# A change to a kernel

A Trainium2 kernel in raw Bass. Each change is traced through the code before it is run; then its result is given, and at the end why.

## The inputs

The reference program's inputs, by name, type and shape:

~~~text
x: float32 [625, 768]
src: int32 [20625]
dst: int32 [20625]
L0_gnn_W: float32 [768, 768]
L0_gnn_b: float32 [768]
L0_ffn_norm1_w: float32 [768]
L0_ffn_norm3_w: float32 [768]
L0_ffn_gate_w: float32 [8, 768]
L0_ffn_w1: float32 [8, 1024, 768]
L0_ffn_b1: float32 [8, 1024]
L0_ffn_w2: float32 [8, 768, 1024]
L0_ffn_b2: float32 [8, 768]
L0_ffn_w3: float32 [8, 1024, 768]
L0_ffn_b3: float32 [8, 1024]
L0_ffn_fc1_w: float32 [2048, 768]
L0_ffn_fc1_b: float32 [2048]
L0_ffn_fc2_w: float32 [768, 2048]
L0_ffn_fc2_b: float32 [768]
L1_gnn_W_fc: float32 [64, 64]
L1_gnn_attn_l: float32 [12, 64]
L1_gnn_attn_r: float32 [12, 64]
L1_gnn_W_res: float32 [64, 64]
L1_ffn_norm_w: float32 [768]
L1_ffn_router_w: float32 [8, 768]
L1_ffn_gate_w: float32 [8, 1536, 768]
L1_ffn_up_w: float32 [8, 1536, 768]
L1_ffn_down_w: float32 [8, 768, 1536]
~~~

## The kernel

This version passes the check below. Parts that the changes do not touch are left out, as marked.

~~~python
import concourse.bass as bass
from concourse import mybir
from contextlib import ExitStack
import struct
F32 = mybir.dt.float32
F16 = mybir.dt.float16
BF16 = mybir.dt.bfloat16
I32 = mybir.dt.int32
ALU = mybir.AluOpType
ACT = mybir.ActivationFunctionType
AX = mybir.AxisListType
T, D, H = 625, 768, 12
HD = D // H
# ... lines 14 to 16 left out
P, NT = 125, 5
# ... lines 18 to 28 left out
NPMAX = NE + (2 * T - NE) // B
NTAB = NPMAX + 1
NS = IS // 128
SPLIT = ((0, 3), (3, 5))
MIXED = (0, 3, 6, 9, 11, 12)
PARTS = (0, 4 * HD, 8 * HD, 11 * HD, D)
RING = 4
WS = 64.0
ROOT = 8.0 ** 0.5
# ... lines 38 to 51 left out
class Phase:
    def __init__(self, sem, name, ic, bias, before):
        self.ic, self.bias, self.n, self.base = ic, bias, B, before
        self.wide = 3 * D
        self.cols = self.wide + (2 if bias else 0)
# ... lines 57 to 74 left out
def bass_gnn_moe_stack(nc, x, src, dst, gnn_w, vecs, gate0, gate1, units0, units_s, units1,
                       bias_out, w_heads, attn_lr, out):
    ctx = ExitStack()
    with ctx:
        def sb(name, shape, dt=F32):
            return ctx.enter_context(nc.sbuf_tensor(name, shape, dt))
        def sem(name):
            return ctx.enter_context(nc.semaphore(name))
        x_slots = nc.dram_tensor("x_slots", [(NTAB + 1) * B, D], F32, kind="Internal").ap()
        y_slots = nc.dram_tensor("y_slots", [(NPMAX + 1) * B, D], F32, kind="Internal").ap()
        steep_d = nc.dram_tensor("steep_d", [3, T], F32, kind="Internal").ap()
# ... lines 86 to 88 left out
        big = sb("big", [128, 7500])
        ext = sb("ext", [128, 6500])
        logs = sb("logs", [P, NT, T])
        mask = sb("mask", [P, NT, T], BF16)
# ... lines 93 to 95 left out
        ident = sb("ident", [128, 128])
# ... lines 97 to 128 left out
        cols = sb("cols", [P, 12, NT])
        a12 = sb("a12", [P, 2, NT, H])
        branch = sb("branch", [P, 2, NT, H])
        region = lambda t, a, n: t[:, a:a + n]
        tD = region(big, 0, KC * T).rearrange("p (c n) -> p c n", c=KC)
        CT = big[0:P, 3750:3750 + NT * T].rearrange("p (t n) -> p t n", t=NT)
        CTD = big[0:PD, 3750:3750 + NT * T].rearrange("p (t n) -> p t n", t=NT)
        absent = z[:, :, :].rearrange("p t d -> p (t d)")[:, 0:NT * T].rearrange("p (t n) -> p t n", t=NT)
        CTh = wl[0:P, :, :].rearrange("p a n -> p (a n)")[:, 2400:2400 + NT * T].rearrange("p (t n) -> p t n", t=NT)
        CTl = wl[0:P, :, :].rearrange("p a n -> p (a n)")[:, 5600:5600 + NT * T].rearrange("p (t n) -> p t n", t=NT)
# ... lines 139 to 142 left out
        xsh = region(big, 0, KC * T // 2).bitcast(F16).rearrange("p (c n) -> p c n", c=KC)
        xsl = region(big, KC * T // 2, KC * T // 2).bitcast(F16).rearrange("p (c n) -> p c n", c=KC)
        junk = [big[0:P, (t * D if t < 4 else 6700):(t * D if t < 4 else 6700) + D] for t in range(NT)]
        yT = region(big, 0, KC * B).rearrange("p (c n) -> p c n", c=KC)
        yrows = region(big, KC * B, 2 * D).rearrange("p (t d) -> p t d", t=2)
        xrows = region(big, 3750, 2 * D).rearrange("p (t d) -> p t d", t=2)
        xTh = region(big, 5286, KC * B // 2).bitcast(F16).rearrange("p (c n) -> p c n", c=KC)
        xTl = region(big, 5814, KC * B // 2).bitcast(F16).rearrange("p (c n) -> p c n", c=KC)
        hh = region(big, 6342, 3 * P).bitcast(F16).rearrange("p (s n) -> p s n", s=2)
        hl = region(big, 6717, 3 * P).bitcast(F16).rearrange("p (s n) -> p s n", s=2)
        bsm = region(big, 7092, 8).rearrange("p (s n) -> p s n", s=RING)
        turned0 = big[0:HALF0 + NE + 1, 3750:3750 + D]
        turned1 = big[0:HALF1, 3750 + D:3750 + 2 * D]
        pick1 = big[0:HALF1, 2592:2592 + T].rearrange("p (t n) -> p t n", t=NT)
        pick0 = ext[0:HALF0 + NE + 1, 5470:5470 + T].rearrange("p (t n) -> p t n", t=NT)
        place0 = big[0:P, 3217:3217 + NT * (HALF0 + NE + 1)].rearrange("p (t n) -> p t n", t=NT)
        place1 = ext[0:P, 6095:6095 + NT * HALF1].rearrange("p (t n) -> p t n", t=NT)
        tbuf = region(big, 7100, 2 * B).rearrange("p (s n) -> p s n", s=2)
        sbuf = region(ext, 4720, 6 * P).rearrange("p (s n) -> p s n", s=2)
        logs16 = logs[:, :, :].rearrange("p t n -> p (t n)").bitcast(F16)
        mask16 = mask[:, :, :].rearrange("p t n -> p (t n)").bitcast(F16)
        rowh = logs16[:, 0:NT * D].rearrange("p (t d) -> p t d", t=NT)
        rowl = [logs16[:, (NT + t) * D:(NT + t + 1) * D] if t < 3 else mask16[:, (t - 3) * D:(t - 2) * D]
                for t in range(NT)]
        place = mask16[:, 2 * D:2 * D + NT * B].rearrange("p (t n) -> p t n", t=NT)
        wg = region(ext, 0, KC * D).rearrange("p (c n) -> p c n", c=KC)
        vst = [(wh if t < 4 else wl)[0:P, :, :].rearrange("p a n -> p (a n)")
               [:, (t % 4) * H * 192:(t % 4 + 1) * H * 192].rearrange("p (h c e) -> p h c e", h=H, c=3)
# ... lines 171 to 181 stand in the diff
        hot = wl32[:, 0:EU * (TP + TH) // 2].bitcast(F16).rearrange("p (s n) -> p s n", s=EU)
        hot2 = wl32[:, 0:EU * (TP + TH) // 2].rearrange("p (s n) -> p s n", s=EU)
        low_v = wl32[0:PD, 2400:2400 + NT * TH].rearrange("p (t n) -> p t n", t=NT)
        high_r = wh32[0:PD, 0:NT * TH].rearrange("p (t n) -> p t n", t=NT)
        high_v = wh32[0:PD, 1600:1600 + NT * TH].rearrange("p (t n) -> p t n", t=NT)
        prob = raw32[:, 0:NT * T].rearrange("p (s n) -> p s n", s=NT)
        weight = raw32[:, 0:3 * T].rearrange("p (s n) -> p s n", s=3)
        weightT = raw32[:, 3 * T:7 * T].rearrange("p (s n) -> p s n", s=4)
        steep = ext[:, 0:3 * T].rearrange("p (s n) -> p s n", s=3)
        power = wl32[0:P, 0:4 * T].rearrange("p (s n) -> p s n", s=4)
        wcols = wl32[:, 2500:2500 + KC * 132].rearrange("p (c n) -> p c n", c=KC)
        wpair = wl32[:, 3292:3548].rearrange("p (m n) -> p m n", m=2)
        wpairT = wl32[:, 3548:3676]
        attn = raw32[0:2 * H, 7 * T:7 * T + 128]
        attnT = wl32[:, 3676:3700]
        pick = ext[0:H, 2000:2000 + H * P].rearrange("p (h n) -> p h n", h=H)
        values = wh32[0:P, 0:NT * H * (HD + 1)].rearrange("p (t h e) -> p t h e", t=NT, h=H)
        a1T = big[0:H, 3750:4375]
        masked = big[0:P, 4375:4375 + 2 * T].rearrange("p (s n) -> p s n", s=2)
        shiftT = big[0:2 * NT, 5625:5625 + 3 * P].rearrange("p (s n) -> p s n", s=3)
        headT = big[0:HD + 1, 6000:6000 + T]
        headn = big[0:P, 6625:6625 + 2 * NT * HD].rearrange("p (s t e) -> p s t e", s=2, t=NT)
        rows = [[(z, xf)[k][:, t, :] for k in range(2)] for t in range(NT)]
        raw = [raw01[:, 0, :], raw01[:, 1, :], region(ext, 0, 3 * D + 2), region(ext, 2400, 3 * D + 2)]
        iota16 = sb("iota16", [P, TP], F16)
        ps = ctx.enter_context(nc.psum_tensor("ps", [128, 8 * BANK], F32))
        def bank(b, n=1):
            return ps[:, b * BANK:(b + n) * BANK]
        def tiles5(two_banks, parts):
            return two_banks[0:parts, 0:NT * 128].rearrange("p (t n) -> p t n", t=NT)[:, :, 0:P]
        a_row = ps[0:P, 0:T]
        flat_row = ps[0:P, 3 * BANK - 2 * P:3 * BANK - 2 * P + T]
        sumsT = bank(4, 2)[0:HD + 1, 0:T]
        sums = bank(6)[0:P, 0:NT * (HD + 1)].rearrange("p (t e) -> p t e", t=NT)
        shift_ps = bank(7)[0:2 * NT, 0:P]
        def all_heads(t):
            return xw[:, t, :].rearrange("p (h e) -> p h e", h=H)
        def count_banks(g):
            at = (g + 1) % 2 * 4
            b = bank(at, 4)[0:PD, :].rearrange("p (t n) -> p t n", t=4)
            return b[:, :, 0:TH], b[:, 0:2, TH:TH + TQ]
        def score_bank(n, n0=0, n1=T):
            return bank(2 * (n % 2), 2)[0:P, n0:n1]
        def key_blocks(n):
# ... lines 226 to 233 stand in the diff
            return bank((0, 2, 4)[t % 3], 2)[:, 0:KC * 128].rearrange("p (c n) -> p c n", c=KC)[:, :, 0:P]
        def z0_turned(c):
            at = (4 * BANK) + c % 3 * NT * 128
            return ps[:, at:at + NT * 128].rearrange("p (t n) -> p t n", t=NT)[:, :, 0:P]
        def degree_rows():
            return bank(6, 2)[0:P, 0:NT * 128].rearrange("p (t n) -> p t n", t=NT)
        def counts_back(i):
            return bank(6 + i % 2).bitcast(F16)[0:P, 0:NT * 128].rearrange("p (t n) -> p t n", t=NT)[:, :, 0:P]
        def node_sum(t):
            return bank((4, 0, 2, 4, 0)[t], 2)[0:P, 0:D]
        def aggregated(i, n0, n1):
            return bank((i + 1) % 2 * 2, 2)[0:P, n0:n1]
        def residual_bank(t):
            return bank((6, 4, 6, 4, 4)[t], 2)[0:P, 0:D]
        def z_turned(t):
# ... lines 249 to 279 left out
        s_part = sem("s_part")
        s_tp = sem("s_tp")
        s_hmm = sem("s_hmm")
        s_nh = sem("s_node_high")
        s_nl = sem("s_node_low")
        s_deg = sem("s_deg")
        s_agg = sem("s_agg")
        s_aggv = sem("s_aggv")
        s_vh = sem("s_vh")
        s_vl = sem("s_vl")
        s_sides = sem("s_sides")
        s_sidev = sem("s_sidev")
        s_sidea = sem("s_sidea")
        s_wT = sem("s_wT")
        s_wTv = sem("s_wTv")
# ... lines 295 to 302 stand in the diff
        s_s = sem("s_s")
        s_mx = sem("s_mx")
        s_exp = sem("s_exp")
        s_rd = sem("s_rd")
        s_lg = sem("s_lg")
        s_lge = sem("s_lge")
        s_xrow = sem("s_xrow")
        s_xt = sem("s_xt")
        s_xh = sem("s_xh")
        s_xl = sem("s_xl")
        s_split = sem("s_split")
        s_rest = sem("s_rest")
        s_place = sem("s_place")
        s_tab = sem("s_tab")
        s_shv = sem("s_shv")
# ... lines 318 to 380 left out
        def ffn_sync(sp, ph):
# ... lines 382 to 384 left out
            def load(i, e, u):
# ... lines 386 to 391 left out
                sp.dma_start(raw[u % RING][:, 0:ph.cols], unit).then_inc(ph.raw[u % RING], 16)
# ... lines 393 to 432 left out
        def scalar_steps(act, ph):
            half = ph.n // 2
            def high(i, u):
                unit_loaded(act, ph, i, u)
                act.wait_ge(ph.down, ph.base + i * ph.ic + u + 1)
                if ph.bias:
                    col = raw[u % RING][:, ph.wide:ph.wide + 2]
                    nc.scalar.activation(bsm[:, u % RING, 0:1], col[:, 0:1], ACT.Copy)
                    nc.scalar.activation(bsm[:, u % RING, 1:2], col[:, 1:2], ACT.Copy, scale=WS)
                nc.scalar.activation(wh[:, u % RING, 0:ph.wide], raw[u % RING][:, 0:ph.wide], ACT.Copy,
                                     scale=WS).then_inc(ph.hi, 1)
            def x_high(i, k):
                act.wait_ge(ph.xt, i * 3 + k + 1)
                if ph.bias:
                    ins = nc.scalar.activation(xTh[:, 2 * k:2 * k + 2, 0:ph.n], x_bank(k, ph), ACT.Copy)
                else:
                    for c in range(2):
                        ins = nc.scalar.activation(xTh[:, 2 * k + c, 0:ph.n], x_bank(k, ph)[:, c, :], ACT.Copy,
# ... lines 451 to 462 left out
            def rows_out(i, r, last):
                act.wait_ge(ph.yt, i * 3 + r + 1)
                act.wait_ge(ph.yfree, i + 1)
                nc.scalar.activation(yrows.rearrange("p t d -> p (t d)")[0:half, r * BANK:(r + 1) * BANK],
                                     bank(Y_BANKS[r] if last else 3)[0:half, :], ACT.Copy).then_inc(ph.yr, 1)
            return high, x_high, gate, rows_out
        def ffn_scalar(act, ph, steps, at_last):
            high, x_high, gate, rows_out = steps
            layer = 0 if ph is ph_0 else 1
            def one_pass(i, last):
                for u in range(ph.ic):
# ... lines 474 to 488 left out
                    if u == ph.ic - 3 and last:
                        act.wait_ge(s_pickT, 2 * layer + 1)
                        nc.scalar.activation(pick0, tiles5(bank(6, 2), HALF0 + NE + 1), ACT.Copy).then_inc(s_pick, 1)
                    if u == ph.ic - 2 and last:
                        act.wait_ge(s_pickT, 2 * layer + 2)
                        nc.scalar.activation(pick1, tiles5(bank(6, 2), HALF1), ACT.Copy).then_inc(s_pick, 1)
                act.wait_ge(ph.down, ph.base + (i + 1) * ph.ic + RING)
                act.wait_ge(ph.yt, i * 3 + 3)
                nc.scalar.activation(yT[:, 0:4, :], y_bank(0, 2, ph), ACT.Copy,
# ... lines 498 to 502 left out
            nc.scalar.activation(turned0[0:HALF0, :], bank(4, 2)[0:HALF0, 0:D], ACT.Copy).then_inc(s_turn0, 1)
            act.wait_ge(ph.yt, at_last * 3 + 5)
            nc.scalar.activation(turned1, bank(6, 2)[0:HALF1, 0:D], ACT.Copy).then_inc(s_turn1, 1)
# ... lines 506 to 541 left out
        def ffn_vector(dve, ph, steps, at_last, step, adds):
# ... lines 543 to 569 left out
            def shares_split(layer):
                base_, rel, wsel, at, own = s8[:, 7, 0:1], rs[:, 0:2, :], rs[:, 3, :], rs[:, 2, :], cols[:, 0:2, :]
# ... lines 572 to 594 left out
        def tensor_steps(pe, ph):
            half = ph.n // 2
            def rows_transposed(k):
                for c in range(2):
                    for t in range(2):
                        ins = nc.tensor.transpose(
                            bank(X_BANKS[k])[:, c * 256 + t * half:c * 256 + (t + 1) * half],
                            xrows[0:half, t, (2 * k + c) * 128:(2 * k + c + 1) * 128], ident[0:half, 0:half])
# ... lines 603 to 636 left out
            def out_transposed(i, r, last):
# ... lines 638 to 641 left out
                for b in range(4):
                    t, c = divmod(4 * r + b, KC)
                    ins = nc.tensor.transpose(bank(Y_BANKS[r] if last else 3)[0:half, b * 128:(b + 1) * 128],
                                              yT[:, c, t * half:(t + 1) * half], ident[:, :])
                ins.then_inc(ph.yt, 1)
            return rows_transposed, up, down, out_transposed
        def ffn_tensor(pe, ph, steps, at_last):
# ... lines 649 to 676 left out
            def picks_transposed(half):
                of, n = ((place0, k0), (place1, HALF1))[half]
                for t in range(NT):
                    ins = nc.tensor.transpose(bank(6, 2)[0:n, t * 128:t * 128 + P], of[:, t, 0:n], ident[0:P, 0:P])
# ... lines 681 to 686 left out
            for b, a0, a1 in ((4, 0, HALF0), (6, HALF0, B)):
                for c in range(KC):
                    ins = nc.tensor.transpose(bank(b, 2)[0:a1 - a0, c * 128:(c + 1) * 128], yT[:, c, a0:a1], ident[:, :])
# ... lines 690 to 705 left out
        def _(sp):
# ... lines 707 to 720 left out
            sp.dma_start(x_slots.rearrange("(t p) d -> p t d", p=B // 2),
                         logs[0:B // 2, 0:2, :].rearrange("p t n -> p (t n)")[:, 0:D].unsqueeze(1).to_broadcast([B // 2, 2 * NTAB + 2, D])).then_inc(s_zero, 16)
            sp.dma_start(y_slots[NE * B:(NPMAX + 1) * B, :].rearrange("(t p) d -> p t d", p=B // 2),
                         logs[0:B // 2, 0:2, :].rearrange("p t n -> p (t n)")[:, 0:D].unsqueeze(1).to_broadcast([B // 2, 2 * (NPMAX + 1 - NE), D])).then_inc(s_zero, 16)
            sp.dma_start(y_slots[0:B, :].rearrange("(t p) d -> p t d", p=B // 2),
                         logs[0:B // 2, 0:2, :].rearrange("p t n -> p (t n)")[:, 0:D].unsqueeze(1).to_broadcast([B // 2, 2, D])).then_inc(s_zero, 16)
# ... lines 727 to 736 left out
            for q in range(2):
# ... lines 738 to 740 left out
                sp.dma_start(attn[:, 64 * q:64 * q + 64],
                             attn_lr.rearrange("a (h e) -> (a h) e", e=HD)).then_inc(s_wl, 16)
# ... lines 743 to 757 left out
        def _(pool):
# ... lines 759 to 770 left out
            nc.gpsimd.memset(ident[:, :], 0.0).then_inc(s_const, 1)
            nc.gpsimd.memset(ones[:, :], 1.0).then_inc(s_const, 1)
            pool.wait_ge(s_const, 5)
            nc.gpsimd.affine_select(out=ident[:, :], in_=ident[:, :], compare_op=ALU.not_equal, fill=1.0, base=0,
# ... lines 775 to 808 left out
                pool.wait_ge(s_joined, NT + 2 * t + 1)
                nc.gpsimd.tensor_tensor(xres[:, t, :], xres[:, t, :], z[:, t, :], ALU.add).then_inc(s_joined, 1)
            def rows_joined():
                for t in range(NT):
                    row_joined(t)
            pool.wait_ge(s_logs, 2)
            nc.gpsimd.tensor_tensor(logs[:, :, :], logs[:, :, :], absent, ALU.subtract).then_inc(s_logs, 1)
            def weight_low(n):
                pool.wait_ge(s_whi, n + 1)
                nc.gpsimd.tensor_tensor(pT[:, 1, n % (2 * NT), :, :], key_blocks(n), pT[:, 0, n % (2 * NT), :, :],
                                        ALU.subtract).then_inc(s_wlo, 1)
            def head_joined(h):
                pool.wait_ge(s_mfin, h + 1)
                at = z[:, :, h * HD:(h + 1) * HD]
                nc.gpsimd.tensor_tensor(at, at, outn, ALU.add).then_inc(s_madd, 1)
# ... lines 824 to 830 stand in the diff
            fence(pool, F_MHA)
            scatter(0, xf)
            pool.wait_ge(s_tab, 1)
            ffn_pool(pool, ph_0, last_pass(pool), lambda: None)
            gather()
            pool.wait_ge(s_turn0, 1)
            nc.gpsimd.memset(wcols[:, :, 128:132], 0.0).then_inc(s_fold, 1)
            nc.gpsimd.memset(wpair, 0.0).then_inc(s_fold, 1)
            def head_added(h):
                pool.wait_ge(s_gout, h + 1)
                at = z[:, :, h * HD:(h + 1) * HD]
                nc.gpsimd.tensor_tensor(at, at, headn[:, h % 2, :, :], ALU.add).then_inc(s_gadd, 1)
            for h in range(H):
                for t in range(NT):
                    pool.wait_ge(s_pow, h * NT + t + 1)
# ... lines 846 to 858 left out
        def _(act):
# ... lines 860 to 864 left out
            def squares(g, t):
                own = slice(PARTS[g], PARTS[g + 1])
                nc.scalar.activation(junk[t][:, own], z[:, t, own], ACT.Square,
                                     accum_out=st[:, t, g, 0:1]).then_inc(s_part, 1)
            def rows_high(half):
                act.wait_ge(s_tp, 3 * half + 3)
                for c in range(3 * half, 3 * half + 3):
                    nc.scalar.activation(xsh[:, c, :].rearrange("p (t n) -> p t n", t=NT), z0_turned(c), ACT.Copy)\
                        .then_inc(s_nh, 1)
            def node_high(t):
                act.wait_ge(s_hmm, t + 1)
                nc.scalar.activation(hth[:, t, :], node_sum(t), ACT.Copy, scale=rs[:, 3, t:t + 1]).then_inc(s_nh, 1)
            def upper_counts(g):
# ... lines 878 to 881 left out
                nc.scalar.activation(high_r[:, 0:4, :], main, ACT.Copy, scale=1.0 / FIELD,
                                     bias=ROUND).then_inc(s_high, 1)
                nc.scalar.activation(high_r[:, 4, :].rearrange("p (a n) -> p a n", a=2), tail, ACT.Copy,
                                     scale=1.0 / FIELD, bias=ROUND).then_inc(s_high, 1)
                act.wait_ge(s_high, 3 * g + 2)
                nc.scalar.activation(high_v[:, :, :], high_r[:, :, :], ACT.Copy, bias=-ROUND).then_inc(s_high, 1)
# ... lines 888 to 893 left out
            nc.scalar.activation(st[:, :, 1, 0], st[:, :, 0, 0], ACT.Copy, scale=-1.0 / D).then_inc(s_part, 1)
# ... lines 895 to 899 left out
            for c in range(KC):
                nc.scalar.activation(wgh[:, c, :], wg[:, c, :], ACT.Copy, scale=WS).then_inc(s_nh, 1)
# ... lines 902 to 917 left out
            nc.scalar.activation(CTh, CT, ACT.Copy).then_inc(s_nh, 1)
# ... lines 919 to 930 left out
            def heads_high(t, h0, h1):
                for s in (0, 2):
                    nc.scalar.activation(vst[t][:, h0:h1, s, :], all_heads(t)[:, h0:h1, :], ACT.Copy,
# ... lines 934 to 947 left out
                    heads_high(t, 0, 1)
            def side_out(h):
                act.wait_ge(s_sides, 2 * h + 2)
                nc.scalar.activation(sides[:, 1, h % 2, :].rearrange("p (t n) -> p t n", t=NT), side_bank(1), ACT.Copy).then_inc(s_sidea, 1)
            def weights(n):
                h, t = divmod(n, NT)
                act.wait_ge(s_mx, n + 1)
                if n >= 3:
                    act.wait_ge(s_wT, 2 * n - 4)
                if t == 0 and h >= 2:
                    act.wait_ge(s_mrec, h - 1)
                nc.scalar.activation(weight[0:P, n % 3, :], score_bank(n), ACT.Exp, bias=cols[:, h % 2, t:t + 1],
                                     accum_out=cols[:, 2 + h % 2, t:t + 1]).then_inc(s_exp, 1)
            def weight_high(n):
                act.wait_ge(s_wTv, 2 * n + 2)
# ... lines 963 to 973 stand in the diff
                h, t = divmod(n, NT)
                weights(n)
                if n == 0:
# ... lines 977 to 984 stand in the diff
                    side_out(h + 1)
                if h in (6, 10):
                    if t == 0:
                        act.wait_ge(s_madd, h - 2)
                    squares((h - 6) // 4, t)
            weight_high(H * NT - 1)
            act.wait_ge(s_madd, H - 1)
# ... lines 992 to 998 stand in the diff
                nc.scalar.activation(xsh[:, :, t * P:(t + 1) * P], turned_rows(t), ACT.Copy).then_inc(s_xh, 1)
            def chances(layer):
                act.wait_ge(s_lge, layer + 1)
                e9 = sm[:, 14:16].rearrange("p a t e -> p (a t e)")[:, 0:NT * (NE + 1)]
                nc.scalar.activation(e9, e9, ACT.Exp, scale=1.0 / WS).then_inc(s_sel, 1)
            def shared_high(j):
                act.wait_ge(ph_0.raw[j % RING], 16 * (j // RING) + 16)
                act.wait_ge(ph_0.down, j + 1)
                nc.scalar.activation(bsm[:, j % RING, 0:1], raw[j % RING][:, 2 * D:2 * D + 1], ACT.Copy)
                nc.scalar.activation(wh[:, j % RING, 0:2 * D], raw[j % RING][:, 0:2 * D], ACT.Copy,
                                     scale=WS).then_inc(ph_0.hi, 1)
            def shared_gate(j):
                n = (SPLIT[j // NS][1] - SPLIT[j // NS][0]) * P
                act.wait_ge(ph_0.up, j + 1)
                act.wait_ge(ph_0.hi, j + 1 + RING)
                nc.scalar.activation(sbuf[:, j % 2, 0:n], shared_up(j)[:, 0:n], ACT.Silu, bias=bsm[:, j % RING, 0:1],
                                     scale=1.0 / WS).then_inc(ph_0.silu, 1)
            def row_scaled(t):
                if t == 0:
                    act.wait_ge(s_var, count["sq"] + 1)
                nc.scalar.activation(xf[:, t, :], xf[:, t, :], ACT.Copy, scale=rs[:, 3, t:t + 1]).then_inc(s_xrow, 1)
# ... lines 1020 to 1057 left out
            nc.scalar.activation(pick, ident[0:H, 0:H].unsqueeze(2).to_broadcast([H, H, P]), ACT.Copy)
            act.wait_ge(s_wl, 16 * 6)
            nc.scalar.activation(wcols[:, :, 0:128], wpair[:, 0:1, :].to_broadcast([128, KC, 128]), ACT.Copy)
            def root_part(t0, t1):
                count["sq"] += 1
                act.wait_ge(s_var, count["sq"])
                nc.scalar.activation(rs[:, 1, t0:t1], rs[:, 0, t0:t1], ACT.Sqrt).then_inc(s_sq, 1)
            root_part(0, 4)
            act.wait_ge(s_fold, 3)
            nc.scalar.activation(wpairT, bank(6)[:, 0:128], ACT.Copy)
            nc.scalar.activation(wcol[:, :], bank(6)[:, 160:160 + KC], ACT.Copy)
            nc.scalar.activation(attnT, bank(6)[:, 128:128 + 2 * H], ACT.Copy).then_inc(s_fold, 1)
# ... lines 1070 to 1072 left out
            for q in range(2):
                ins = nc.scalar.activation(to[64 * q:64 * q + 64, q], folded[64 * q:64 * q + 64, q], ACT.Copy)
            ins.then_inc(s_fold, 1)
            for t in range(NT):
# ... lines 1077 to 1079 left out
                nc.scalar.activation(tD[:, :, t * P:(t + 1) * P], z_turned(t), ACT.Copy).then_inc(s_zTa, 1)
            def residual_out(t):
                act.wait_ge(s_res, t + 1)
                nc.scalar.activation(z[:, t, :], residual_bank(t), ACT.Copy).then_inc(s_fta, 1)
# ... lines 1084 to 1090 left out
            def shift_out(h):
# ... lines 1092 to 1095 left out
                nc.scalar.activation(shiftT[:, h % 3, :], shift_ps, ACT.Copy).then_inc(s_shTa, 1)
            def sums_out(h):
# ... lines 1098 to 1100 left out
                nc.scalar.activation(headT, sumsT, ACT.Copy).then_inc(s_sumT, 1)
            def head_out(h):
# ... lines 1103 to 1105 left out
                for t in range(NT):
                    ins = nc.scalar.activation(headn[:, h % 2, t, :], sums[:, t, 0:HD], ACT.Copy,
                                               scale=cols[:, 9 + h % 2, t:t + 1])
# ... lines 1109 to 1130 left out
            def row_split(t):
                act.wait_ge(s_xrow, NT + t + 1)
                nc.scalar.activation(rowh[:, t, :], z[:, t, :], ACT.Copy).then_inc(s_split, 1)
# ... lines 1134 to 1149 left out
        def _(dve):
# ... lines 1151 to 1198 left out
            step(nc.vector.tensor_scalar(hot[96:128, :, ROWS:TP],
                                         ident[96:128, P:P + 1].unsqueeze(2).to_broadcast([32, EU, TP - ROWS]),
# ... lines 1201 to 1222 left out
            def upper_added(g):
                to, of = CTD[:, :, TH - 1:T], high_v[:, :, 0:T - TH + 1]
# ... lines 1225 to 1247 left out
                    if g and j == j0 + 3:
                        lower_added(g - 1)
                    if g == len(GROUPS) - 1 and j == j0 + 5:
                        rows_low(0)
                    if j == 6:
                        row_roots_asked()
                    if j == 7:
                        rows_shifted()
            g = len(GROUPS) - 1
            rows_low(1)
            for c in range(KC):
                dve.wait_ge(s_nh, NH_W + c + 1)
                nc.vector.scalar_tensor_tensor(out=wgl[:, c, :], in0=wg[:, c, :], scalar=WS, in1=wgh[:, c, :],
                                               op0=ALU.mult, op1=ALU.subtract).then_inc(s_nl, 1)
            lower_counts(g)
# ... lines 1263 to 1271 stand in the diff
            dve.wait_ge(s_deg, 1)
            nc.vector.tensor_scalar(rs[:, 0, :], degree_rows()[:, :, PD - 1], 1.0, None, ALU.add).then_inc(s_var, 1)
            dve.wait_ge(s_vec[0], 16)
            dve.wait_ge(s_vec[1], 16)
            nc.vector.tensor_tensor(xres[:, 0, :], xres[:, 0, :], vec[:, 0, :], ALU.add)
            root_of(dinv[:, :])
            step(nc.vector.tensor_scalar(rs[:, 3, :], dinv[:, :], 1.0 / WS, None, ALU.mult))
            step(nc.vector.tensor_tensor(rs[:, 2, :], rs[:, 3, :], dinv[:, :], ALU.mult))
            nc.vector.memset(dot[0:1, 0:1], 0.0).then_inc(s_var, 1)
            step(nc.vector.tensor_tensor(xres[:, 1, :], xres[:, 1, :], vec[:, 0, :], ALU.add))
            def node_low(t):
                dve.wait_ge(s_nh, NH_H[t] + 1)
                nc.vector.scalar_tensor_tensor(out=htl[:, t, :], in0=node_sum(t), scalar=rs[:, 3, t:t + 1],
                                               in1=hth[:, t, :], op0=ALU.mult, op1=ALU.subtract).then_inc(s_nl, 1)
                nc.vector.scalar_tensor_tensor(out=xres[:, t, :], in0=node_sum(t), scalar=rs[:, 2, t:t + 1],
# ... lines 1287 to 1327 left out
            def heads_low(t, h0, h1):
                nc.vector.scalar_tensor_tensor(out=vst[t][:, h0:h1, 1, :], in0=all_heads(t)[:, h0:h1, :],
                                               scalar=pair[:, 2, t, 1:2], in1=vst[t][:, h0:h1, 0, :], op0=ALU.mult,
# ... lines 1331 to 1337 left out
            for t in range(NT):
# ... lines 1339 to 1368 left out
                nc.vector.tensor_scalar(tmp[:, 1:2], inv[:, 1:2], 1.0 / ROOT, None, ALU.mult)
# ... lines 1370 to 1375 left out
                elif more_:
                    row_weighted_1(t + 1, 0, HD)
# ... lines 1378 to 1382 left out
                if h >= 2:
                    dve.wait_ge(s_s, (h - 1) * NT)
                nc.vector.tensor_copy(sides[:, 0, h % 2, :].rearrange("p (t n) -> p t n", t=NT), side_bank(0)).then_inc(s_sidev, 1)
            def top(n):
                h, t = divmod(n, NT)
                dve.wait_ge(s_s, n + 1)
                nc.vector.tensor_reduce(cols[:, h % 2, t:t + 1], score_bank(n), AX.X, ALU.max,
                                        negate=True).then_inc(s_mx, 1)
            def weights_out(n):
                if n >= 4:
                    dve.wait_ge(s_wlo, n - 3)
                for k, blocks in enumerate(block_banks()):
                    dve.wait_ge(s_wT, 2 * n + k + 1)
                    nc.vector.tensor_copy(weightT[0:P, n % 4, 3 * P * k:(3 + 2 * k) * P], blocks).then_inc(s_wTv, 1)
            def sums_inverted(h):
# ... lines 1398 to 1410 stand in the diff
            for n in range(H * NT):
                h, t = divmod(n, NT)
                top(n)
                if n == 1:
                    for k in (NT - 2, NT - 1):
                        dve.wait_ge(s_vh, 2 * k + 5)
# ... lines 1417 to 1431 stand in the diff
                return ins
# ... lines 1433 to 1442 stand in the diff
            step(row_weighted(PARTS[3], D))
            fence(dve, F_MHA)
            bc = lambda a: a.unsqueeze(2).to_broadcast([P, NT, NE])
            per_t = lambda a: a.unsqueeze(1).to_broadcast([P, NT, NE])
            flat = lambda a, n: a.rearrange("p a t e -> p (a t e)")[:, 0:n]
            lgs, eq, oh, sel, lg2 = sm[:, 0], sm[:, 1], sm[:, 2:4], sm[:, 4], sm[:, 5]
            slot0, slot, prod, rev = sm[:, 6], sm[:, 7], sm[:, 10:12], cst8[:, 0]
            held = flat(sm[:, 8:10], (NT + 1) * NE).rearrange("p (t e) -> p t e", e=NE)
            more = flat(prod, 3 * NE).rearrange("p (e k) -> p e k", k=3)
            upper_ = flat(sm[:, 12:14], NE * NE).rearrange("p (e f) -> p e f", e=NE)
            e9 = flat(sm[:, 14:16], NT * (NE + 1)).rearrange("p (t e) -> p t e", e=NE + 1)
            rel = sm[:, 5].rearrange("p t e -> p (t e)")[:, 0:2 * NT].rearrange("p (k t) -> p k t", k=2)
            tops, best = rs[:, 0:2, :], rs[:, 2, :]
            rank = bank(7)[0:P, 128:128 + NT * NE].rearrange("p (t e) -> p t e", t=NT)
            counts = bank(7)[0:P, 128 + NT * NE:128 + (NT + 1) * NE]
# ... lines 1458 to 1499 left out
            def passes_counted(layer):
                dve.wait_ge(s_rk, layer + 1)
                step(nc.vector.tensor_tensor(more, counts.unsqueeze(2).to_broadcast([P, NE, 3]), over[:, :, :],
                                             ALU.is_gt))
                step(nc.vector.tensor_reduce(s8[:, 1, :], more, AX.X, ALU.add))
                step(nc.vector.tensor_tensor(upper_, s8[:, 1:2, :].to_broadcast([P, NE, NE]), upto[:, :, :], ALU.mult))
                step(nc.vector.tensor_reduce(s8[:, 4, :], upper_, AX.X, ALU.add))
                step(nc.vector.tensor_tensor(s8[:, 5, :], s8[:, 4, :], s8[:, 1, :], ALU.subtract))
            def slots():
# ... lines 1509 to 1514 left out
                step(nc.vector.tensor_tensor(prod, oh, slot.unsqueeze(1).to_broadcast([P, 2, NT, NE]), ALU.mult))
# ... lines 1516 to 1528 left out
            def table():
                at = 4
                step(nc.vector.tensor_tensor(tabf[:, 1, :, :], s8[0:1, at:at + 1, :].to_broadcast([1, NTAB, NE]),
# ... lines 1532 to 1622 left out
            def roots_asked(t0, t1):
                for t in range(t0, t1):
                    ins = nc.vector.bn_aggr(mv[:, t, :], st[:, t, 0:2, :].rearrange("p a b -> p (a b)"))
                step(ins)
                nc.vector.tensor_scalar(rs[:, 0, t0:t1], mv[:, t0:t1, 1], 1e-5, None, ALU.add).then_inc(s_var, 1)
            def roots_of(t0, t1):
                count["sq"] += 1
                dve.wait_ge(s_sq, count["sq"])
                var, root_, tmp, inv = (rs[:, k, t0:t1] for k in range(4))
# ... lines 1632 to 1636 left out
                for t in range(t0, t1):
# ... lines 1638 to 1657 left out
            for t in range(NT):
                dve.wait_ge(s_ft, t + 1)
                for b in range(2):
                    at = (4 + 2 * (t % 2) + b) * BANK
                    three = ps[0:P, at:at + 3 * 132].rearrange("p (c n) -> p c n", c=3)
                    nc.vector.tensor_copy(
                        values[:, t, 6 * b:6 * b + 6, 0:HD].rearrange("p (c q) e -> p c q e", c=3),
# ... lines 1665 to 1671 left out
            nc.vector.memset(values[:, :, :, HD:HD + 1], 1.0)
# ... lines 1673 to 1675 left out
            step(nc.vector.tensor_tensor(gates[:, 1, :, :], gates[:, 1, :, :],
                                         wcol[:, :].unsqueeze(2).to_broadcast([128, KC, NE]), ALU.mult))
            gates_split(1)
            def edge_top(h, t):
# ... lines 1680 to 1684 left out
                nc.vector.tensor_tensor_reduce(out=masked[:, n % 2, :], in0=a_row, in1=mask[:, t, :],
                                               scale=1.0, scalar=-1e28, op0=ALU.add, op1=ALU.max,
                                               accum_out=cols[:, h % 3, t:t + 1]).then_inc(s_gm, 1)
            def shifts(h):
                a2 = a12[:, 1, :, h]
                both_ = cols[:, 5 + 2 * (h % 2):7 + 2 * (h % 2), :]
                dve.wait_ge(s_gm, h * NT + NT)
                nc.vector.tensor_tensor(cols[:, 3, :], cols[:, h % 3, :], a2, ALU.add).then_inc(s_gseq, 1)
                dve.wait_ge(s_gseq, h * 2 + 1)
                nc.vector.scalar_tensor_tensor(out=cols[:, 4, :], in0=cols[:, 3, :], scalar=0.2, in1=cols[:, 3, :],
# ... lines 1695 to 1698 left out
                nc.vector.tensor_tensor(both_[:, 0, :], a2, cols[:, 4, :], ALU.subtract)
                nc.vector.scalar_tensor_tensor(out=both_[:, 1, :], in0=a2, scalar=0.2, in1=cols[:, 4, :],
# ... lines 1701 to 1711 left out
            def sums_inverted(h):
# ... lines 1713 to 1715 left out
                nc.vector.tensor_scalar(cols[:, 11, :], sums[:, :, HD], 1e-37, None, ALU.max).then_inc(s_gz, 1)
                dve.wait_ge(s_gz, h + 1)
                nc.vector.reciprocal(cols[:, 9 + h % 2, :], cols[:, 11, :]).then_inc(s_grec, 1)
            def mixed(q):
                own = slice(MIXED[q] * HD, MIXED[q + 1] * HD)
# ... lines 1721 to 1724 left out
            def mixed_stats(q):
                own = slice(MIXED[q] * HD, MIXED[q + 1] * HD)
# ... lines 1727 to 1729 left out
            def last_mixed():
                own = slice((H - 1) * HD, D)
                last = headn[:, (H - 1) % 2, :, :]
                dve.wait_ge(s_gadd, H - 2)
                step(nc.vector.tensor_tensor(last, sums[:, :, 0:HD], cols[:, 9 + (H - 1) % 2, :].unsqueeze(2)
                                             .to_broadcast([P, NT, HD]), ALU.mult))
# ... lines 1736 to 1806 left out
        def _(pe):
            def rows_transposed_0(half):
                for c in range(3 * half, 3 * half + 3):
                    for t in range(NT):
                        ins = nc.tensor.transpose(z0_turned(c)[:, t, :], z[:, t, c * 128:(c + 1) * 128], ident[0:P, 0:P])
# ... lines 1812 to 1863 left out
            for i in range(NT):
                ins = nc.tensor.transpose(degree_rows()[:, i, 0:PD], CTD[:, NT - 1, i * P:(i + 1) * P],
                                          ident[0:PD, 0:PD])
# ... lines 1867 to 1905 left out
            def sides_transposed(h):
                for s in range(2):
                    if h:
                        pe.wait_ge(s_wTv, 2 * (h * NT - 3) + s - 1)
                    for t in range(NT):
# ... lines 1911 to 1916 left out
                        ins = nc.tensor.transpose(side_bank(s)[:, t, :],
                                                  vst[t][:, h, s:s + 2, :].rearrange("p c e -> p (c e)"),
                                                  ident16[0:P, 0:P])
                    ins.then_inc(s_sides, 1)
            def scores(n):
# ... lines 1922 to 1928 left out
                for n0, n1 in ((0, BANK), (BANK, T)):
# ... lines 1930 to 1933 left out
                ins.then_inc(s_s, 1)
            def weights_transposed(n):
                h, t = divmod(n, NT)
                pe.wait_ge(s_exp, n + 1)
                for k, blocks in enumerate(block_banks()):
                    if n:
                        pe.wait_ge(s_wTv, 2 * n - 1 + k)
                    if t == 2 and h + 1 < H:
                        pe.wait_ge((s_sidev, s_sidea)[k], h + 2)
                    if t == 0 and n < NT:
                        pe.wait_ge((s_sidev, s_sidea)[k], 1)
                    for b in range(3 - k):
                        at = 3 * k + b
                        ins = nc.tensor.transpose(blocks[:, b * P:(b + 1) * P],
                                                  weight[0:P, n % 3, at * P:(at + 1) * P], ident[0:P, 0:P])
# ... lines 1949 to 1972 stand in the diff
                h, t = divmod(n, NT)
                if n + 1 < H * NT:
                    scores(n + 1)
                if 1 <= n <= H * NT:
                    weights_transposed(n - 1)
                if t == 2 and h + 1 < H:
# ... lines 1979 to 1989 stand in the diff
                if t >= 3:
                    pe.wait_ge(s_xl, layer * NT + t - 2)
                for c in range(KC):
                    ins = nc.tensor.transpose(turned_rows(t)[:, c, :], of[:, t, c * 128:(c + 1) * 128], ident[0:P, 0:P])
                ins.then_inc(s_xt, 1)
            def logits(layer, t):
                pe.wait_ge(s_xl, layer * NT + t + 1)
                for c in range(KC):
                    for part in (xsh, xsl):
                        ins = nc.tensor.matmul(bank(7)[0:P, t * 2 * NE:(t + 1) * 2 * NE], part[:, c, t * P:(t + 1) * P],
                                               g16[:, layer, c, :], start=c == 0 and part is xsh,
                                               stop=c == KC - 1 and part is xsl)
                if t == NT - 1:
                    ins.then_inc(s_lg, 1)
            def ranks(layer):
# ... lines 2005 to 2010 left out
            def shared_first(j):
                t0, t1 = SPLIT[j // NS]
                n = (t1 - t0) * P
                pe.wait_ge(ph_0.lo, j + 1 + RING)
                pe.wait_ge(ph_0.h, j + 1)
                if j % NS == 0:
                    pe.wait_ge(s_xl, t1)
                if j == NS + 2:
                    pe.wait_ge(s_shv, 1)
                for c in range(KC):
                    w_ = slice(c * 128, (c + 1) * 128)
                    for k, (l_, r_) in enumerate(((wh, xsh), (wh, xsl), (wl, xsh))):
                        ins = nc.tensor.matmul(shared_up(j)[:, 0:n], l_[:, j % RING, w_], r_[:, c, t0 * P:t1 * P],
                                               start=c == 0 and k == 0, stop=c == KC - 1 and k == 2)
                ins.then_inc(ph_0.up, 1)
            def shared_second(j):
                t0, t1 = SPLIT[j // NS]
# ... lines 2028 to 2031 left out
                for t in range(t0, t1):
                    own = slice((t - t0) * P, (t - t0 + 1) * P)
# ... lines 2034 to 2065 left out
            nc.tensor.transpose(bank(6)[:, 0:128], wpair[:, 0, :], ident[:, :])
            nc.tensor.transpose(bank(6)[:, 160:160 + KC], wrow[:, :], ident[0:KC, 0:KC])
            nc.tensor.transpose(bank(6)[:, 128:128 + 2 * H], attn, ident[0:2 * H, 0:2 * H]).then_inc(s_fold, 1)
            pe.wait_ge(s_fold, 4)
            nc.tensor.matmul(bank(7)[:, 0:2 * H], wpairT, attnT, start=True, stop=True).then_inc(s_fold, 1)
            def z_transposed(t):
# ... lines 2072 to 2076 left out
                for c in range(KC):
                    ins = nc.tensor.transpose(z_turned(t)[:, c, :], z[:, t, c * 128:(c + 1) * 128], ident[0:P, 0:P])
# ... lines 2079 to 2104 left out
            for t in range(NT):
                ins = nc.tensor.transpose(bank(4, 2)[0:H, t * 128:t * 128 + P], a12[:, 0, t, :], ident[0:P, 0:P])
            ins.then_inc(s_a1t, 1)
            def source_row(h):
                if h:
                    pe.wait_ge(s_gm, h * NT)
                for n0, n1 in ((0, BANK), (BANK, T)):
# ... lines 2112 to 2114 left out
            def shifts_transposed(h):
# ... lines 2116 to 2118 left out
                nc.tensor.transpose(shift_ps, cols[:, 5 + 2 * (h % 2):7 + 2 * (h % 2), :]
                                    .rearrange("p a t -> p (a t)"), ident[0:P, 0:P]).then_inc(s_shT, 1)
# ... lines 2121 to 2128 left out
            def head_chunk(h, t):
# ... lines 2130 to 2132 left out
                for n0, n1 in ((0, BANK), (BANK, T)):
# ... lines 2134 to 2136 left out
            def head_back(h):
# ... lines 2138 to 2140 left out
                for t in range(NT):
                    ins = nc.tensor.transpose(sums[:, t, :], headT[:, t * P:(t + 1) * P],
                                              ident[0:HD + 1, 0:HD + 1])
# ... lines 2144 to 2196 left out
def kernel(x, src, dst, L0_gnn_W, L0_gnn_b, L0_ffn_norm1_w, L0_ffn_norm3_w, L0_ffn_gate_w, L0_ffn_w1, L0_ffn_b1,
# ... lines 2198 to 2218 left out
    arrays = {
        "x": np.asarray(x), "src": np.asarray(src), "dst": np.asarray(dst), "gnn_w": np.asarray(L0_gnn_W),
        "vecs": np.stack([np.asarray(v) for v in (L0_gnn_b, L0_ffn_norm1_w, L0_ffn_norm3_w, L1_ffn_norm_w)]),
        "gate0": np.asarray(L0_ffn_gate_w).T, "gate1": np.asarray(L1_ffn_router_w).T,
# ... lines 2223 to 2227 left out
        "w_heads": np.stack([np.asarray(L1_gnn_W_fc).T, np.asarray(L1_gnn_W_res).T], 1),
# ... lines 2229 to 2234 left out
    result = nc.dram_tensor("out_0", (T, D), F32, kind="ExternalOutput").ap()
# ... lines 2236 to 2238 left out
~~~

## The check

Each version is built for the chip and then run in the instruction-level simulator with its race detector on. The run must end, and the outputs must be finite and agree with the reference within bounds. A version can fail by a data race, a semaphore race, a deadlock, NaN or inf, wrong values, a read of memory that it has not written, or a refusal by the build. The simulator fills memory that was never written with NaN and refuses most reads of bytes that still belong to an earlier tile.

## Change 1, to the kernel above

~~~diff
--- before.py
+++ after.py
@@ -171,11 +171,9 @@
                for t in range(NT)]
         sides = region(big, 3840, 1250).bitcast(F16).rearrange("p (s q n) -> p s q n", s=2, q=2)
         xw = ext[0:P, 0:NT * D].rearrange("p (t d) -> p t d", t=NT)
-        outT = region(big, 5715, T)
         outn = big[0:P, 6340:6340 + NT * HD].rearrange("p (t e) -> p t e", t=NT)
         pT = ext[0:P, 0:6250].bitcast(F16).rearrange("p (s q k n) -> p s q k n", s=2, q=2 * NT, k=NT)
         ident16 = sb("ident16", [128, 128], F16)
-        both = sb("both", [128, HD])
         raw32 = raw01[0:P, :, :].rearrange("p a n -> p (a n)")
         wl32 = wl[:, :, :].rearrange("p a n -> p (a n)").bitcast(F32)
         wh32 = wh[:, :, :].rearrange("p a n -> p (a n)").bitcast(F32)
@@ -226,8 +224,10 @@
             return weightT[0:P, n % 4, :].rearrange("p (k n) -> p k n", k=NT)
         def block_banks():
             return bank(4)[0:P, 0:3 * P], bank(5)[0:P, 0:2 * P]
-        def weighted_tiles():
-            return bank(6, 2)[:, 0:NT * 128].rearrange("p (t n) -> p t n", t=NT)[:, :, 0:P]
+        def weighted(h):
+            return bank(6 + h % 2)[0:P, 0:NT * HD].rearrange("p (t e) -> p t e", t=NT)
+        def weighted_row(h, t):
+            return weighted(h + 1 if h == H - 1 and t == NT - 1 else h)[:, t, :]
         def side_bank(s):
             return bank(4 + s).bitcast(F16)[:, 0:NT * 128].rearrange("p (t n) -> p t n", t=NT)[:, :, 0:P]
         def turned_rows(t):
@@ -295,8 +295,6 @@
         s_whi = sem("s_whi")
         s_wlo = sem("s_wlo")
         s_mpv = sem("s_mpv")
-        s_mout = sem("s_mout")
-        s_mback = sem("s_mback")
         s_mrec = sem("s_mrec")
         s_mfin = sem("s_mfin")
         s_madd = sem("s_madd")
@@ -824,7 +822,7 @@
             for n in range(1, H * NT):
                 weight_low(n - 1)
                 h, t = divmod(n, NT)
-                if t == 3 and h >= 2:
+                if t == 1 and h >= 2:
                     head_joined(h - 2)
             weight_low(H * NT - 1)
             head_joined(H - 2)
@@ -963,11 +961,6 @@
                 if n >= 2 * NT:
                     act.wait_ge(s_mpv, n - 2 * NT + 1)
                 nc.scalar.activation(pT[:, 0, n % (2 * NT), :, :], key_blocks(n), ACT.Copy).then_inc(s_whi, 1)
-            def sum_out(h):
-                act.wait_ge(s_mpv, h * NT + NT)
-                if h:
-                    act.wait_ge(s_mback, h)
-                nc.scalar.activation(outT.rearrange("p (t n) -> p t n", t=NT), weighted_tiles(), ACT.Copy).then_inc(s_mout, 1)
             side_out(0)
             heads_high(NT - 2, 1, H)
             for n in range(H * NT):
@@ -977,8 +970,6 @@
                     heads_high(NT - 1, 1, H)
                 if n in (1, 2):
                     row_out(NT - 3 + n)
-                if t == 3 and h:
-                    sum_out(h - 1)
                 if n:
                     weight_high(n - 1)
                 if t == 2 and h + 1 < H:
@@ -992,7 +983,6 @@
             for t in range(NT):
                 squares(2, t)
             nc.scalar.activation(early[:, :], least[:, :], ACT.Sqrt)
-            sum_out(H - 1)
             fence(act, F_MHA)
             def row_high(layer, t):
                 act.wait_ge(s_xt, layer * NT + t + 1)
@@ -1263,9 +1253,6 @@
             upper_added(g)
             lower_added(g)
             nc.vector.tensor_copy(ident16[:, :], ident[:, :])
-            for a in range(2):
-                nc.vector.tensor_scalar(both[64 * a:64 * a + 64, :], ident[64 * a:64 * a + 64, 64 * a:64 * a + 64],
-                                        ROOT, None, ALU.mult)
             dve.wait_ge(s_small, 48)
             step(nc.vector.tensor_scalar(upto[:, :, :], upto[:, :, :], 0.0, None, ALU.is_ge))
             gates_split(0)
@@ -1398,13 +1385,13 @@
                 dve.wait_ge(s_exp, h * NT + NT)
                 nc.vector.reciprocal(cols[:, 4 + h % 2, :], cols[:, 2 + h % 2, :]).then_inc(s_mrec, 1)
             def fin(h):
-                dve.wait_ge(s_mback, h + 1)
+                dve.wait_ge(s_mpv, h * NT + NT)
                 dve.wait_ge(s_mrec, h + 1)
                 if h:
                     dve.wait_ge(s_madd, h)
-                nc.vector.tensor_tensor(outn, bank(7)[0:P, 128:128 + NT * HD].rearrange("p (t e) -> p t e", t=NT),
-                                        cols[:, 4 + h % 2, :].unsqueeze(2).to_broadcast([P, NT, HD]), ALU.mult)\
-                    .then_inc(s_mfin, 1)
+                nc.vector.scalar_tensor_tensor(out=outn, in0=weighted(h), scalar=ROOT,
+                                               in1=cols[:, 4 + h % 2, :].unsqueeze(2).to_broadcast([P, NT, HD]),
+                                               op0=ALU.mult, op1=ALU.mult).then_inc(s_mfin, 1)
             side_out(0)
             row_weighted_1(NT - 1, HD, D)
             masked_counts(NT - 1)
@@ -1417,15 +1404,14 @@
                         heads_low(k, 1, H)
                 if n:
                     weights_out(n - 1)
-                if t == 1 and h >= 2:
-                    fin(h - 2)
+                if t == NT - 1 and h:
+                    fin(h - 1)
                 if t == 2 and h + 1 < H:
                     side_out(h + 1)
                 if t == 1 and h:
                     sums_inverted(h - 1)
             weights_out(H * NT - 1)
             sums_inverted(H - 1)
-            fin(H - 2)
             def row_weighted(n0, n1):
                 for t in range(NT):
                     ins = nc.vector.tensor_tensor(xf[:, t, n0:n1], z[:, t, n0:n1], vec[:, 0, n0:n1], ALU.mult)
@@ -1433,10 +1419,15 @@
             dve.wait_ge(s_vec[0], 32)
             dve.wait_ge(s_madd, H - 1)
             row_weighted(0, PARTS[3])
-            dve.wait_ge(s_mback, H)
+            last = cols[:, 4 + (H - 1) % 2, :]
+            dve.wait_ge(s_mrec, H)
+            nc.vector.tensor_scalar(last, last, ROOT, None, ALU.mult).then_inc(s_mrec, 1)
+            dve.wait_ge(s_mrec, H + 1)
             for t in range(NT):
+                if t in (0, NT - 1):
+                    dve.wait_ge(s_mpv, (H - 1) * NT + (NT - 1 if t == 0 else NT))
                 ins = nc.vector.scalar_tensor_tensor(
-                    out=z[:, t, PARTS[3]:D], in0=bank(7)[0:P, 128 + t * HD:128 + (t + 1) * HD],
+                    out=z[:, t, PARTS[3]:D], in0=weighted_row(H - 1, t),
                     scalar=cols[:, 4 + (H - 1) % 2, t:t + 1], in1=z[:, t, PARTS[3]:D], op0=ALU.mult, op1=ALU.add)
             ins.then_inc(s_madd, 1)
             dve.wait_ge(s_madd, H)
@@ -1949,24 +1940,16 @@
                     ins.then_inc(s_wT, 1)
             def tile_weighted(n):
                 h, t = divmod(n, NT)
-                if t == 0 and h:
-                    pe.wait_ge(s_mout, h)
-                if t == NT - 1 and h:
-                    pe.wait_ge(s_mfin, h)
+                if t == 0 and h >= 2:
+                    pe.wait_ge(s_mfin, h - 1)
+                if n == H * NT - 1:
+                    pe.wait_ge(s_mfin, H - 1)
                 pe.wait_ge(s_wlo, n + 1)
                 for k in range(NT):
-                    v = vst[k][:, h, 0:2, :].rearrange("p c e -> p (c e)")
-                    for s in range(2):
-                        ins = nc.tensor.matmul(weighted_tiles()[:, t, :], v, pT[:, s, n % (2 * NT), k, :],
-                                               start=k == 0 and s == 0, stop=k == NT - 1 and s == 1)
+                    for a, b in ((0, 0), (0, 1), (1, 0)):
+                        ins = nc.tensor.matmul(weighted_row(h, t), pT[:, a, n % (2 * NT), k, :], vst[k][:, h, b, :],
+                                               start=k == a == b == 0, stop=k == NT - 1 and a == 1)
                 ins.then_inc(s_mpv, 1)
-            def sum_back(h, t0, t1):
-                pe.wait_ge(s_mout, h + 1)
-                for t in range(t0, t1):
-                    ins = nc.tensor.matmul(bank(7)[0:P, 128 + t * HD:128 + (t + 1) * HD], outT[:, t * P:(t + 1) * P],
-                                           both[:, :], start=True, stop=True)
-                if t1 == NT:
-                    ins.then_inc(s_mback, 1)
             sides_transposed(0)
             scores(0)
             for n in range(H * NT + 3):
@@ -1979,11 +1962,6 @@
                     sides_transposed(h + 1)
                 if n >= 3:
                     tile_weighted(n - 3)
-                if t == NT - 1 and h:
-                    sum_back(h - 1, 0, 3)
-                if t == 0 and h >= 2:
-                    sum_back(h - 2, 3, NT)
-            sum_back(H - 1, 0, NT)
             fence(pe, F_MHA)
             def rows_turned(layer, of, t):
                 pe.wait_ge(s_xrow, layer * NT + t + 1)
~~~

### Trace

1. Hunks in order.
   - Regions: `outT` (big 5715:6340) and `both` go.
   - PSUM views: `weighted_tiles` becomes `weighted(h)`, bank 6+h%2, [125, 5, 64]. `weighted_row` sends head 11, tile 4 to `weighted(12)`.
   - `s_mout` and `s_mback` go.
   - GpSimd: `head_joined(h - 2)` moves from t==3 to t==1.
   - ACT: `sum_out`, its loop call and its tail call go.
   - DVE: the `both` build goes; `fin` reads `weighted(h)` times ROOT and moves to `t == NT - 1` as `fin(h - 1)`; the tail `fin(H - 2)` goes; the tail scales `last`, takes `s_mrec` to H+1, and reads `weighted_row`.
   - PE: `tile_weighted` swaps operands, does three products and waits on `s_mfin`; `sum_back` goes.

2. Space and names. 5·64 fp32 is 1280 bytes, inside one 2 KiB bank; SBUF use only shrinks. The printed users of `outT`, `both`, `s_mout` and `s_mback` are all deleted. No printed line is left using them.

3. Operands and values. The stationary operand is `pT[:, a, n % 10, k, :]`, [125 keys, 125 queries] fp16. The moving operand is `vst[k][:, h, b, :]`, [125 keys, 64] fp16. The product is [125 queries, 64] fp32, the shape of `weighted_row`. Is `pT` key-major? `weights_transposed` turns each [query, key] block, so partitions are keys. `heads_high` writes c = 0 and 2, `heads_low` writes c = 1, so b = 0, 1 are high and low parts. The old form summed all four high/low products; the new one drops only low times low, about 2^-22 relative. The old `both` held ROOT on two stacked identities; now `scalar=ROOT` carries it, and for head 11 the scaled `last`. Scale is kept.

4. Flags. `start=k == a == b == 0` is true only at k=0, a=0, b=0; `stop` at k=4, (1,0). Fifteen matmuls make a group, and each group closes before the next opens on PE. A start clears bits, not data, over the bank (the Trainium skill's PSUM page), so finished tiles 0 to t-1 of the head keep their sums.

5. Can PE overwrite a bank that DVE has not read? Head 0 writes bank 6 and head 1 bank 7. Head 2, tile 0 (n=10) waits `s_mfin` >= 1, which is `fin(0)`. Head 7 (n=35) waits 6, `fin(5)`, the last reader of bank 7. Head 11 (n=55) waits 10, `fin(9)`. Closed by `pe.wait_ge(s_mfin, h - 1)`.

6. Does DVE read a bank while PE writes it? `fin(h)` waits `s_mpv` >= 5h+5, all of head h. PE then writes head h+1 in the other bank, and head h+2 is blocked by step 5. At the tail, DVE waits 59 and reads tiles 0 to 3 from bank 7 while n=59 may be writing. That tile goes to `weighted(12)`, bank 6, whose reader `fin(10)` is awaited by `pe.wait_ge(s_mfin, H - 1)`. Tile 4 is read after `s_mpv` >= 60. Bank 7 has no writer then, so no collision arises.

7. Earlier readers of banks 6 and 7, such as `counts_back`. Tile 0 still waits `s_wlo` 1, which follows `weight_high(0)` and `weights_out(0)`, and that DVE op is issued after `masked_counts(NT - 1)`. New tile t covers columns 64t to 64t+63 of bank 6, all inside what old tiles up to t covered. Bank 7 is first written at n=5, formerly n=4. The order is no weaker than before, and the gate is still `pe.wait_ge(s_wlo, n + 1)`.

8. `outn` is one buffer. `fin(h)` waits `s_madd` >= h, which is `head_joined(h-1)`; that in turn waits `s_mfin` >= h. The alternation holds with GpSimd at either t. Calls: DVE h=1..11 gives `fin(0..10)`; GpSimd h=2..11 gives joins 0..9, then `head_joined(10)`. Each head appears once, and head 11 is added by DVE.

9. Could the moved waits form a cycle? Take h=5. PE at loop trip 28 does `tile_weighted(25)` and needs `fin(3)`, on DVE at n=24. That needs `s_mpv` 20 (PE trip 22), `weights_out(23)` (PE trip 24) and `s_madd` 3, which is `head_joined(2)` on GpSimd at n=21. That join comes after `weight_low(20)` and needs `fin(2)` at DVE n=19. All lie behind PE trip 28. First trip: `fin(0)` at DVE n=9 needs `s_mpv` 5, PE trip 7. Last: n=59 needs `fin(10)`, which needs `s_mpv` 55 and `head_joined(9)` (n=56), which needs `fin(9)` (n=54). No edge points forward.

10. ACT's own waits. At h=6 it asks `s_madd` >= 4: `head_joined(3)`, GpSimd n=26, after `fin(3)` at DVE n=24; ACT has already issued `weight_high(25)`. At h=10 it asks 8: `head_joined(7)`, GpSimd n=46. After the loop, `s_madd` 11 is `head_joined(10)` after `fin(10)`. The chain ends.

11. What did the removed ACT waits protect? `sum_out` waited on `s_mpv` and `s_mback`. The `pT` slots keep `act.wait_ge(s_mpv, n - 2 * NT + 1)`. The other `sides` half is rewritten by `side_out`, after `weights` waited on `s_mx`, which covers scores of the head that last used that slot. On PE, `s_mout` guarded only the old tiles, replaced by `s_mfin`. The body of `fence` is left out; DVE and PE still reach it after the last read and matmul.

12. The tail scalar. `last` is `cols[:, 5, :]`, written by `sums_inverted(11)`, the twelfth `s_mrec`. DVE waits H, multiplies in place, increments, then waits H+1 before using it as the per-partition scalar. The stale-scalar hazard that the Trainium skill's VectorE page describes is met by that second wait. Every printed `s_mrec` increment comes from DVE, and ACT asks at most 10, so no wait can be met by the wrong one. In `fin(h-1)` at n=5h+4, `s_mrec` >= h follows `sums_inverted(h-1)` at n=5h+1.

13. Legality. `fin` has one PSUM input, an SBUF broadcast and an immediate, all starting at partition 0; output is SBUF. The tail multiply-add also has one PSUM tensor. Both are legal.

14. Weighing. No fault followed from the printed lines. The riskiest access is the tail read of bank 7 beside the final tile's matmul; `weighted_row` moving that tile to bank 6, with `pe.wait_ge(s_mfin, H - 1)`, closes it. A pass is forecast, with some doubt left for hidden lines such as `fence`.

Verdict before the run: it passes the check (chance of passing: 90 in 100).

### Result

The version passed the check. It also gave the right result on a Trainium2 chip.

## Why change 1 passed

A near version failed with a data race:

~~~text
PsumBankConflict: PSUM bank conflict (core 0): DVE READ(ps) and the earlier PE WRITE(ps) both use PSUM bank 7, partitions 0-31, and nothing orders them: the earlier instruction is PE instruction #2940 and engine DVE is only synchronized with PE instructions through #2925.
Prior Instruction I-9905 :  PE Matmult out=[dt.float32@ps_set+3840:[[4096, 125], [1, 64]]] in=[dt.float16@wl_set+2112:[[9216, 125], [1, 64]], dt.float16@ext_set+12375:[[13000, 125], [1, 125]]] start_tensor_calc=False stop_tensor_calc=True tile_size=(128, 128) tile_position=(0, 0)  update:S[s_mpv]++1
[cut]
~~~

From that version to this one (the hunks that bear on the fault; 4 others are left out):

~~~diff
--- before.py
+++ after.py
@@ -228,4 +227,6 @@
         def weighted(h):
             return bank(6 + h % 2)[0:P, 0:NT * HD].rearrange("p (t e) -> p t e", t=NT)
+        def weighted_row(h, t):
+            return weighted(h + 1 if h == H - 1 and t == NT - 1 else h)[:, t, :]
         def side_bank(s):
             return bank(4 + s).bitcast(F16)[:, 0:NT * 128].rearrange("p (t n) -> p t n", t=NT)[:, :, 0:P]
@@ -1424,10 +1420,13 @@
             dve.wait_ge(s_madd, H - 1)
             row_weighted(0, PARTS[3])
+            last = cols[:, 4 + (H - 1) % 2, :]
             dve.wait_ge(s_mrec, H)
+            nc.vector.tensor_scalar(last, last, ROOT, None, ALU.mult).then_inc(s_mrec, 1)
+            dve.wait_ge(s_mrec, H + 1)
             for t in range(NT):
                 if t in (0, NT - 1):
                     dve.wait_ge(s_mpv, (H - 1) * NT + (NT - 1 if t == 0 else NT))
                 ins = nc.vector.scalar_tensor_tensor(
-                    out=z[:, t, PARTS[3]:D], in0=weighted(H - 1)[:, t, :],
+                    out=z[:, t, PARTS[3]:D], in0=weighted_row(H - 1, t),
                     scalar=cols[:, 4 + (H - 1) % 2, t:t + 1], in1=z[:, t, PARTS[3]:D], op0=ALU.mult, op1=ALU.add)
             ins.then_inc(s_madd, 1)
@@ -1944,8 +1943,10 @@
                 if t == 0 and h >= 2:
                     pe.wait_ge(s_mfin, h - 1)
+                if n == H * NT - 1:
+                    pe.wait_ge(s_mfin, H - 1)
                 pe.wait_ge(s_wlo, n + 1)
                 for k in range(NT):
                     for a, b in ((0, 0), (0, 1), (1, 0)):
-                        ins = nc.tensor.matmul(weighted(h)[:, t, :], pT[:, a, n % (2 * NT), k, :], vst[k][:, h, b, :],
+                        ins = nc.tensor.matmul(weighted_row(h, t), pT[:, a, n % (2 * NT), k, :], vst[k][:, h, b, :],
                                                start=k == a == b == 0, stop=k == NT - 1 and a == 1)
                 ins.then_inc(s_mpv, 1)
~~~

The place most likely to break is the tail. DVE starts adding head 11's tiles 0 to 3 once `s_mpv` reaches 59, while PE may still be running the last tile, n=59. With `weighted(h)` alone, head 11 sits in bank 7 for all five tiles, so the read and the write meet in one bank.

The near version did that. Its message has DVE reading bank 7 while a PE matmul that increments `s_mpv` is unordered with it. The output starts at `ps_set+3840`: bank 7 begins at 3584, and 3840 − 3584 = 256 = 4·64, so it is tile 4. Disjoint columns do not help: the Trainium skill's PSUM page makes bank × quadrant the unit of collision, and that rule decides the case.

Here `weighted_row` sends (head 11, tile 4) to `weighted(12)`, bank 6. That bank's previous reader is `fin(10)`, and `if n == H * NT - 1: pe.wait_ge(s_mfin, H - 1)` makes PE wait for eleven `fin` completions. DVE reads tile 4 only after `s_mpv` reaches 60. The other bank reuses are held by `pe.wait_ge(s_mfin, h - 1)` and by `fin` waiting `h * NT + NT`.

The trace in hindsight. The forecast was right. Step 6 decided it: 59 against n=59, bank 6 for the last tile, and the `s_mfin` wait of 11. Steps 5 and 8 recount correctly.

One small slip is in step 7: the new tiles are not all inside the columns that the old tiles covered. Each old tile used 125 of its 128 columns, so new tile 1, columns 64 to 127, takes in columns 125 to 127, which no old tile wrote. Collisions go by bank and quadrant, and bank 6 was already written from n=0, so the ordering conclusion stands. Step 11 says that on PE `s_mout` guarded only the old tiles; `sum_back` also waited on it before reading `outT`, but both are deleted.

Steps 7 and 11 rested partly on left-out lines, the earlier bank users and the body of `fence`. The pass settles those doubts for the simulated run, and the chip also gave the right result.

To carry over. When a consumer starts on part of a PSUM bank before the producer's last matmul into it, check the bank and quadrant, not the columns; if the last piece moves to another bank, check that PE waits for that bank's previous reader.
